# A change to a kernel

A Trainium2 kernel in raw Bass. Each change is traced through the code before it is run; then its result is given, and at the end why.

## The inputs

From the reference program:

~~~python
kernel_name = 'mk_seq_preln_d1_jaxref_r4_3d0f44'
_drawn_inputs = setup_inputs
def setup_inputs(seed: int=0):
    np.random.seed(seed)
    _w = jnp.asarray
    def _L0_attn_setup():
        import jax, jax.numpy as jnp
        import numpy as np
        HIDDEN = 1024
        NUM_HEADS = 32
        HEAD_DIM = HIDDEN // NUM_HEADS
        def _fp8_roundtrip(x):
            return x.astype(jnp.float8_e4m3fn).astype(jnp.float32)
        key = jax.random.key(seed)
        ks = jax.random.split(key, 10)
        B, S = (2, 1024)
        hidden_states = jax.random.normal(ks[0], (B, S, HIDDEN), dtype=jnp.float32)
        scale = 0.02
        def lin(kw, kb):
            w = jax.random.normal(kw, (HIDDEN, HIDDEN), dtype=jnp.float32) * scale
            b = jax.random.normal(kb, (HIDDEN,), dtype=jnp.float32) * scale
            return (w, b)
        wq, bq = lin(ks[1], ks[2])
        wk, bk = lin(ks[3], ks[4])
        wv, bv = lin(ks[5], ks[6])
        wl, bl = lin(ks[7], ks[8])
        wq, bq = (_fp8_roundtrip(wq), _fp8_roundtrip(bq))
        wk, bk = (_fp8_roundtrip(wk), _fp8_roundtrip(bk))
        wv, bv = (_fp8_roundtrip(wv), _fp8_roundtrip(bv))
        return {'hidden_states': hidden_states, 'wq': wq, 'bq': bq, 'wk': wk, 'bk': bk, 'wv': wv, 'bv': bv, 'wl': wl, 'bl': bl}
    _L0_attn_in = _L0_attn_setup()
    def _L0_ffn_setup():
        import jax, jax.numpy as jnp
        import numpy as np
        B, S, D_IN, D_OUT = (2, 512, 1024, 1024)
        E, K, R = (8, 2, 16)
        SCALING = 32.0 / 16.0
        key = jax.random.key(seed)
        ks = jax.random.split(key, 6)
        x = jax.random.normal(ks[0], (B, S, D_IN), dtype=jnp.float32)
        gate_w = jax.random.normal(ks[1], (E, D_IN), dtype=jnp.float32) * 0.02
        base_w = jax.random.normal(ks[2], (D_OUT, D_IN), dtype=jnp.float32) * 0.02
        base_b = jax.random.normal(ks[3], (D_OUT,), dtype=jnp.float32) * 0.02
        lora_A = jax.random.normal(ks[4], (E, R, D_IN), dtype=jnp.float32) * 0.02
        lora_B = jax.random.normal(ks[5], (E, D_OUT, R), dtype=jnp.float32) * 0.02
        return {'x': x, 'gate_w': gate_w, 'base_w': base_w, 'base_b': base_b, 'lora_A': lora_A, 'lora_B': lora_B}
    _L0_ffn_in = _L0_ffn_setup()
    _d = {'L0_attn_hidden_states': _L0_attn_in['hidden_states'], 'L0_attn_wq': _L0_attn_in['wq'], 'L0_attn_bq': _L0_attn_in['bq'], 'L0_attn_wk': _L0_attn_in['wk'], 'L0_attn_bk': _L0_attn_in['bk'], 'L0_attn_wv': _L0_attn_in['wv'], 'L0_attn_bv': _L0_attn_in['bv'], 'L0_attn_wl': _L0_attn_in['wl'], 'L0_attn_bl': _L0_attn_in['bl'], 'L0_ffn_gate_w': _L0_ffn_in['gate_w'], 'L0_ffn_base_w': _L0_ffn_in['base_w'], 'L0_ffn_base_b': _L0_ffn_in['base_b'], 'L0_ffn_lora_A': _L0_ffn_in['lora_A'], 'L0_ffn_lora_B': _L0_ffn_in['lora_B']}
    _x0 = _d['L0_attn_hidden_states']
    _d['L0_attn_hidden_states'] = jax.random.normal(jax.random.fold_in(jax.random.key(seed), 1), (2, 2048, 1024), dtype=_x0.dtype)
    del _x0
    return _d
def setup_inputs(seed=0):
    import zlib
    import numpy as np
    out = dict(_drawn_inputs(seed))
    spreads = {}
    factors = {'L0_attn_bq': 31.796, 'L0_attn_bk': 25.72, 'L0_attn_bv': 8.0, 'L0_ffn_base_b': 3.589}
    for name, (base, spread) in spreads.items():
        noise = np.random.default_rng([zlib.crc32(name.encode()), seed]).standard_normal(out[name].shape)
        drawn = base * np.exp(spread * noise) if base else spread * noise
        out[name] = jnp.asarray(drawn.astype(out[name].dtype))
    for name, factor in factors.items():
        out[name] = (out[name] * factor).astype(out[name].dtype)
    return out
~~~

## The kernel

This version passes the check below. Parts that the changes do not touch are left out, as marked.

~~~python
from contextlib import ExitStack
import concourse.bass as bass
from concourse import mybir
P = 128
QD = 32
NQ = P // QD
HID = 1024
HEADS = 32
HD = HID // HEADS
assert HD == QD and HEADS == QD
KC = HID // P
HALF = 512
NB = HID // HALF
EXPERTS = 8
RANK = 16
ER = EXPERTS * RANK
AG = ER + EXPERTS
# ... lines 18 to 20 left out
W_SCALE_EXP = 14
SCORE_SCALE = 1.0 / float(HD) ** 0.5
ALU = mybir.AluOpType
ACT = mybir.ActivationFunctionType
AX = mybir.AxisListType
F32 = mybir.dt.float32
F16 = mybir.dt.float16
I32 = mybir.dt.int32
# ... lines 29 to 34 stand in the diff
        def sb(name, shape, dt=F32):
            return ctx.enter_context(nc.sbuf_tensor(name, shape, dt))
        def ps(name, shape, dt=F32):
# ... lines 38 to 45 stand in the diff
        bias = {g: sb(f"bias_{g}", [P, HID]) for g in GROUPS}
        ident = sb("ident", [P, P])
        expert_no = sb("expert_no", [P, EXPERTS])
# ... lines 49 to 55 stand in the diff
        w_clamped = sb("w_clamped", [P, NG])
        w_exp = sb("w_exp", [P, NG], I32)
        w_scale_bits = sb("w_scale_bits", [P, NG], I32)
        w_undo_bits = sb("w_undo_bits", [P, NG], I32)
        w_scale = w_scale_bits[:, :].bitcast(F32)
        w_undo = w_undo_bits[:, :].bitcast(F32)
        lora_scale0 = sb("lora_scale0", [P, 1])
        lora_scale = sb("lora_scale", [P, 1])
        block_diag_len = QD * P
        work = sb("work", [P, block_diag_len + 9 * HID])
        at = [0]
        def carve(n):
# ... lines 68 to 75 stand in the diff
        soft = carve(HID)
        pt = carve(HID)
        assert at[0] == KC * HID
        ld = carve(HID)
        xn = carve(HID)
# ... lines 81 to 89 stand in the diff
        turned3 = turned.rearrange("p (t c) -> p t c", t=QD)
        x_hi = sb("x_hi", [P, KC, P], F16)
        x_lo = sb("x_lo", [P, KC, P], F16)
        x2_hi = sb("x2_hi", [P, KC, P], F16)
        x2_lo = sb("x2_lo", [P, KC, P], F16)
        low = sb("low", [P, ER])
        low_t = sb("low_t", [P, P])
        stats = sb("stats", [P, 2, 2, 6])
# ... lines 98 to 104 left out
        logits = sb("logits", [P, EXPERTS])
# ... lines 106 to 109 left out
        e2 = sb("e2", [P, 1])
        e_sum = sb("e_sum", [P, 1])
        w1 = sb("w1", [P, 1])
        w2 = sb("w2", [P, 1])
        hot1 = sb("hot1", [P, EXPERTS])
        hot2 = sb("hot2", [P, EXPERTS])
        w_full = sb("w_full", [P, EXPERTS])
        acc = [ps(f"acc{i}", [P, HALF]) for i in range(3)]
        turn_ps = ps("turn_ps", [P, HID])
        attn_ps = ps("attn_ps", [P, HID])
        low_ps = ps("low_ps", [P, HALF])
        w_loaded = [sem(f"w_loaded{k}") for k in range(KC)]
        ag_loaded = sem("ag_loaded")
        const_loaded = sem("const_loaded")
        ident_zero = sem("ident_zero")
        consts_set = sem("consts_set")
        sum_chunk = sem("sum_chunk")
        max_part = sem("max_part")
        max_all = sem("max_all")
        scale_step = sem("scale_step")
        scale_ready = sem("scale_ready")
# ... lines 131 to 136 stand in the diff
        flag_ready = sem("flag_ready")
        w_lo_done = sem("w_lo_done")
        diag_zero = sem("diag_zero")
        lora_scaled = sem("lora_scaled")
        ld_loaded = sem("ld_loaded")
        res_loaded = sem("res_loaded")
        y_stored = sem("y_stored")
        mv1 = sem("mv1")
        var1 = sem("var1")
        root1 = sem("root1")
        rstd1 = sem("rstd1")
        xn1_ready = sem("xn1_ready")
# ... lines 149 to 151 left out
        k_acc = sem("k_acc")
        q_acc = sem("q_acc")
        v_acc = sem("v_acc")
        k_biased = sem("k_biased")
        q_biased = sem("q_biased")
        v_biased = sem("v_biased")
# ... lines 158 to 179 left out
        x2t_done = sem("x2t_done")
# ... lines 181 to 188 left out
        e_summed = sem("e_summed")
        w1_ready = sem("w1_ready")
        w2_ready = sem("w2_ready")
        hots_ready = sem("hots_ready")
        full_ready = sem("full_ready")
        low_ready = sem("low_ready")
        low_turned = sem("low_turned")
        lowt_ready = sem("lowt_ready")
# ... lines 197 to 202 stand in the diff
            return ap[bass.ds(t * P, P), :]
        def pipeline(eng, step, tail):
            step(0, prev=False, nxt=True)
            with eng.Fori(1, T - 1) as t:
                step(t, prev=True, nxt=True)
            step(T - 1, prev=True, nxt=False)
            tail(T)
# ... lines 210 to 229 stand in the diff
                sp.wait_ge(base_free, 2 * p + 4)
                sp.dma_start(rows(out, p), y).then_inc(y_stored, 16)
            def step(t, prev, nxt):
                if prev and nxt:
                    sp.wait_ge(xn1_ready, t + 1)
                    sp.dma_start(ld, rows(x, t + 1)).then_inc(ld_loaded, 16)
                if prev:
                    sp.wait_ge(x1_ready, t)
                    sp.dma_start(res, rows(x, t)).then_inc(res_loaded, 16)
                    store(t - 1)
            pipeline(sp, step, lambda t: store(t - 1))
            sp.wait_ge(y_stored, 16 * (T + 1))
        @block.gpsimd
        def _(pool):
            def root(t, i, mv_ready, var_ready, root_ready, rstd_ready):
                pool.wait_ge(mv_ready, t + 1)
                nc.gpsimd.tensor_tensor(var[:, i:i + 1], mv[:, i, 1:2], eps[:, :], ALU.add).then_inc(var_ready, 1)
                pool.wait_ge(var_ready, t + 1)
                nc.gpsimd.tensor_tensor(root_var[:, i:i + 1], var[:, i:i + 1], pow_half[:, :],
                                        ALU.pow).then_inc(root_ready, 1)
                pool.wait_ge(root_ready, t + 1)
                nc.gpsimd.tensor_tensor(rstd[:, i:i + 1], root_var[:, i:i + 1], x_scale[:, :],
                                        ALU.mult).then_inc(rstd_ready, 1)
            nc.gpsimd.memset(ident[:, :], 0.0).then_inc(ident_zero, 1)
            pool.wait_ge(ident_zero, 1)
            nc.gpsimd.affine_select(out=ident[:, :], in_=ident[:, :], compare_op=ALU.not_equal, fill=1.0, base=0,
                                    pattern=[[-1, P]], channel_multiplier=1).then_inc(consts_set, 1)
            for e in range(EXPERTS):
                nc.gpsimd.memset(expert_no[:, e:e + 1], float(e)).then_inc(consts_set, 1)
            nc.gpsimd.memset(eps[:, :], LN_EPS).then_inc(consts_set, 1)
            nc.gpsimd.memset(pow_half[:, :], -0.5).then_inc(consts_set, 1)
            nc.gpsimd.memset(x_scale[:, :], 2.0 ** X_SCALE_EXP).then_inc(consts_set, 1)
# ... lines 262 to 271 stand in the diff
            def base_bias(p):
# ... lines 273 to 279 stand in the diff
            def step(t, prev, nxt):
                if nxt:
                    pool.wait_ge(xn1_ready, t + 1)
                    root(t + 1, 0, mv1, var1, root1, rstd1)
                if prev:
                    norm2(t - 1)
                pool.drain()
                pool.wait_ge(diag_zero, 1)
                pool.wait_ge(qt_ready, t + 1)
                if prev:
                    pool.wait_ge(ctx_acc, t)
                spread(qdiag_ready)
                if prev:
                    base_bias(t - 1)
                else:
                    pool.wait_ge(lo_flagged, 1)
                    nc.gpsimd.partition_all_reduce(lo_flag_all[:, :], lo_flag[:, :], P, RMAX).then_inc(lo_reduced, 1)
                pool.drain()
                pool.wait_ge(diag_zero, 1)
                pool.wait_ge(vt_ready, t + 1)
                pool.wait_ge(scored, t + 1)
                spread(vdiag_ready)
            def tail(t):
                norm2(t - 1)
                base_bias(t - 1)
# ... lines 305 to 318 stand in the diff
                    act.wait_ge(done, 2 * t + h + 1)
                    c = KC // 2
                    nc.scalar.copy(dst[:, h * c:(h + 1) * c, :],
# ... lines 322 to 334 stand in the diff
                nc.scalar.activation(e2[:, :], gap[:, :], ACT.Exp).then_inc(e2_ready, 1)
            def low_copy(p):
                act.wait_ge(low_turned, p + 1)
                nc.scalar.copy(low_t[:, :], low_ps[:, 0:P]).then_inc(lowt_ready, 1)
            def step(t, prev, nxt):
                act.wait_ge(qt_ready, t + 1)
# ... lines 341 to 346 stand in the diff
                if nxt:
                    act.wait_ge(v_acc, 2 * t + 2)
                    rows_hi(t + 1, x_hi, xt_done, xhi_ready)
                if prev:
                    low_copy(t - 1)
                act.wait_ge(shifted, t + 1)
                nc.scalar.activation(soft, soft, ACT.Exp, scale=SCORE_SCALE).then_inc(exped, 1)
                act.wait_ge(vt_ready, t + 1)
                act.wait_ge(scored, t + 1)
                spread(vdiag_ready)
            def tail(t):
                rows_hi(t - 1, x2_hi, x2t_done, x2hi_ready)
                gate_exp(t - 1)
                low_copy(t - 1)
            pipeline(act, step, tail)
        @block.vector
# ... lines 363 to 369 stand in the diff
                dve.wait_ge(max_all, j + 1)
                nc.vector.tensor_scalar(w_clamped[:, j:j + 1], w_max[:, j:j + 1], 2.0 ** -90, None,
                                        ALU.max).then_inc(scale_step, 1)
                dve.wait_ge(scale_step, 2 * j + 1)
                nc.vector.tensor_single_scalar(w_exp[:, j:j + 1], w_clamped[:, j:j + 1].bitcast(I32), 0x7F800000,
                                               ALU.bitwise_and).then_inc(scale_step, 1)
                dve.wait_ge(scale_step, 2 * j + 2)
                nc.vector.tensor_scalar(w_scale_bits[:, j:j + 1], w_exp[:, j:j + 1], -1.0,
                                        float((W_SCALE_EXP + 254) << 23), ALU.mult, ALU.add).then_inc(scale_ready, 1)
                nc.vector.tensor_scalar(w_undo_bits[:, j:j + 1], w_exp[:, j:j + 1],
# ... lines 380 to 417 stand in the diff
            def ln_stats(i, src, mean_ready):
                for h in range(2):
                    nc.vector.bn_stats(stats[:, i, h, :], src[:, h * HALF:(h + 1) * HALF])
                dve.drain()
                nc.vector.bn_aggr(mv[:, i, :], stats[:, i, :, :].rearrange("p a b -> p (a b)")).then_inc(mean_ready, 1)
            def normalise(t, i, src, rstd_ready, ready):
                dve.wait_ge(rstd_ready, t + 1)
                nc.vector.tensor_scalar(xn, src, mv[:, i, 0:1], rstd[:, i:i + 1], ALU.subtract,
                                        ALU.mult).then_inc(ready, 1)
            def rows_lo(t, dst, hi, hi_ready, ready):
                c = KC // 2
                for h in range(2):
                    dve.wait_ge(hi_ready, 2 * t + h + 1)
                    nc.vector.tensor_tensor(dst[:, h * c:(h + 1) * c, :],
                                            turn_ps[:, h * HALF:(h + 1) * HALF].rearrange("p (k n) -> p k n", k=c),
                                            hi[:, h * c:(h + 1) * c, :], ALU.subtract).then_inc(ready, 1)
            def add_bias(t, n, g, j, bank, acc_done, biased):
                dve.wait_ge(acc_done, 2 * t + n + 1)
                s = slice(n * HALF, (n + 1) * HALF)
                nc.vector.scalar_tensor_tensor(out=ev[:, s], in0=acc[bank][:, :], scalar=w_undo[:, j:j + 1],
                                               in1=bias[g][:, s], op0=ALU.mult, op1=ALU.add).then_inc(biased, 1)
            ev_heads = ev.rearrange("p (h d) -> p h d", h=HEADS)
            dve.wait_ge(ld_loaded, 16)
# ... lines 441 to 453 stand in the diff
                dve.wait_ge(best_ready, p + 1)
                nc.vector.tensor_tensor(gap[:, :], best[:, 1:2], best[:, 0:1], ALU.subtract).then_inc(gap_ready, 1)
                nc.vector.max_index(best_at[:, :], best[:, :], logits[:, :]).then_inc(best_found, 1)
                dve.wait_ge(best_found, p + 1)
                nc.vector.tensor_copy(best_no[:, :], best_at[:, :]).then_inc(no_ready, 1)
                dve.wait_ge(e2_ready, p + 1)
                nc.vector.tensor_scalar(e_sum[:, :], e2[:, :], 1.0, None, ALU.add).then_inc(e_summed, 1)
                dve.wait_ge(e_summed, p + 1)
                nc.vector.reciprocal(w1[:, :], e_sum[:, :]).then_inc(w1_ready, 1)
                dve.wait_ge(w1_ready, p + 1)
                nc.vector.tensor_tensor(w2[:, :], e2[:, :], w1[:, :], ALU.mult).then_inc(w2_ready, 1)
                dve.wait_ge(no_ready, p + 1)
                nc.vector.tensor_scalar(hot1[:, :], expert_no[:, :], best_no[:, 0:1], w1[:, 0:1], ALU.is_equal,
                                        ALU.mult).then_inc(hots_ready, 1)
                dve.wait_ge(w2_ready, p + 1)
                nc.vector.tensor_scalar(hot2[:, :], expert_no[:, :], best_no[:, 1:2], w2[:, 0:1], ALU.is_equal,
                                        ALU.mult).then_inc(hots_ready, 1)
                dve.wait_ge(hots_ready, 2 * p + 2)
                nc.vector.tensor_tensor(w_full[:, :], hot1[:, :], hot2[:, :], ALU.add).then_inc(full_ready, 1)
                dve.wait_ge(full_ready, p + 1)
                nc.vector.scalar_tensor_tensor(
                    out=low[:, :].rearrange("p (e r) -> p e r", e=EXPERTS),
                    in0=acc[0][:, 0:ER].rearrange("p (e r) -> p e r", e=EXPERTS), scalar=lora_scale[:, 0:1],
                    in1=w_full[:, :].unsqueeze(2).to_broadcast([P, EXPERTS, RANK]),
                    op0=ALU.mult, op1=ALU.mult).then_inc(low_ready, 1)
            def finish(p, n):
                s = slice(n * HALF, (n + 1) * HALF)
# ... lines 481 to 487 stand in the diff
                nc.vector.transpose(ev_heads, attn_ps[:, :].rearrange("p (t h) -> p h t", t=QD)
                                    ).then_inc(ctx_turned, 1)
                dve.wait_ge(ctx_turned, p + 1)
                dve.wait_ge(res_loaded, 16 * (p + 1))
                dve.wait_ge(base_free, 2 * p + 2)
                nc.vector.tensor_tensor(x1, ev, res, ALU.add).then_inc(x1_ready, 1)
                dve.wait_ge(x1_ready, p + 1)
            def norm2(p):
# ... lines 496 to 506 stand in the diff
                nc.vector.transpose(kt.rearrange("p (t h) -> p h t", t=QD), ev_heads).then_inc(kt_ready, 1)
                dve.wait_ge(kt_ready, t + 1)
# ... lines 509 to 519 stand in the diff
                nc.vector.transpose(turned.rearrange("p (t h) -> p h t", t=QD), ev_heads).then_inc(qt_ready, 1)
# ... lines 521 to 537 stand in the diff
                                    ev.rearrange("p (h d) -> p d h", h=HEADS)).then_inc(vt_ready, 1)
                dve.wait_ge(vt_ready, t + 1)
                if prev:
                    gating(t - 1)
                if nxt:
                    dve.wait_ge(v_acc, 2 * t + 2)
                    rows_lo(t + 1, x_lo, x_hi, xhi_ready, xlo_ready)
                if not prev:
                    flag_low_parts()
                dve.wait_ge(scored, t + 1)
                scores = attn_ps[:, :].rearrange("p (t c) -> p t c", t=QD)
                s3 = soft.rearrange("p (t c) -> p t c", t=QD)
                nc.vector.tensor_reduce(top[:, :], scores, AX.X, ALU.max).then_inc(top_ready, 1)
# ... lines 551 to 558 stand in the diff
                nc.vector.reciprocal(inv[:, :], den[:, :]).then_inc(inv_ready, 1)
# ... lines 560 to 565 stand in the diff
                nc.vector.transpose(pt, soft).then_inc(pt_ready, 1)
                if prev:
                    finish(t - 1, 1)
                else:
                    publish_flag()
                dve.wait_ge(pt_ready, t + 1)
            def tail(t):
                attention_end(t - 1)
                ln_stats(1, x1, mv2)
                norm2(t - 1)
                rows_lo(t - 1, x2_lo, x2_hi, x2hi_ready, x2lo_ready)
                gating(t - 1)
                dve.wait_ge(y_stored, 16 * t)
                finish(t - 1, 0)
                finish(t - 1, 1)
            pipeline(dve, step, tail)
        @block.tensor
        def _(pe):
            pe.wait_ge(consts_set, EXPERTS + 4)
            def turn_rows(t, xn_ready, done):
                pe.wait_ge(xn_ready, t + 1)
                for k in range(KC):
                    mm = nc.tensor.transpose(turn_ps[:, k * P:(k + 1) * P], xn[:, k * P:(k + 1) * P], ident[:, :])
                    if k % (KC // 2) == KC // 2 - 1:
                        mm.then_inc(done, 1)
            def attend_one(moving, i):
                return nc.tensor.matmul(attn_ps[:, i * QD:(i + 1) * QD], diag[:, i, :],
                                        moving[:, i * QD:(i + 1) * QD], start=True, stop=True)
            def project(t, g, n, bank, done, any_low, moving=None, first=0, attended=None):
                cols = slice(n * HALF, (n + 1) * HALF)
                dst = acc[bank][:, :]
                for k in range(KC):
                    nc.tensor.matmul(dst, x_hi[:, k, :], w_hi[g][:, k, cols], start=(k == 0), stop=False)
                    if moving is not None:
                        attend_one(moving, first + k)
                if any_low is None:
                    for k in range(KC):
                        nc.tensor.matmul(dst, x_hi[:, k, :], w_lo[g][:, k, cols], start=False, stop=False)
                else:
                    with pe.If(any_low > 0):
                        for k in range(KC):
                            nc.tensor.matmul(dst, x_hi[:, k, :], w_lo[g][:, k, cols], start=False, stop=False)
                for k in range(KC):
                    mm = nc.tensor.matmul(dst, x_lo[:, k, :], w_hi[g][:, k, cols], start=False, stop=(k == KC - 1))
                    if k == KC - 1:
                        mm.then_inc(done, 1)
                    if moving is not None:
# ... lines 613 to 618 stand in the diff
                dst = acc[0][:, 0:AG]
                for k in range(KC):
                    nc.tensor.matmul(dst, x2_hi[:, k, :], ag_hi[:, k, :], start=(k == 0), stop=False)
                    nc.tensor.matmul(dst, x2_hi[:, k, :], ag_lo[:, k, :], start=False, stop=False)
                    mm = nc.tensor.matmul(dst, x2_lo[:, k, :], ag_hi[:, k, :], start=False, stop=(k == KC - 1))
                mm.then_inc(ag_acc, 1)
            def turn_low(p):
                pe.wait_ge(low_ready, p + 1)
                nc.tensor.transpose(low_ps[:, 0:P], low[:, :], ident[:, :]).then_inc(low_turned, 1)
            def dense(n, moving=None, tokens=range(0)):
                cols = slice(n * HALF, (n + 1) * HALF)
                dst = acc[1 + n][:, :]
                parts = ((x2_hi, w_hi["base"]), (x2_hi, w_lo["base"]), (x2_lo, w_hi["base"]))
# ... lines 632 to 639 left out
            def dense_lora(p):
                pe.wait_ge(lowt_ready, p + 1)
                for n in range(NB):
                    nc.tensor.matmul(acc[1 + n][:, :], low_t[:, :], lora_up[:, n * HALF:(n + 1) * HALF],
                                     start=False, stop=True).then_inc(base_acc, 1)
            def context_ready(p):
                pe.wait_ge(vdiag_ready, NQ * (p + 1))
                pe.wait_ge(pt_ready, p + 1)
            turn_rows(0, xn1_ready, xt_done)
            any_low = [None]
            def step(t, prev, nxt):
# ... lines 651 to 657 stand in the diff
                if prev:
                    pe.wait_ge(base_free, 2 * t - 1)
                    context_ready(t - 1)
                project(t, "k", 1, 1, k_acc, any_low[0], moving=pt if prev else None)
# ... lines 662 to 679 stand in the diff
                if nxt:
                    if prev:
                        pe.wait_ge(x2lo_ready, 2 * t)
                    turn_rows(t + 1, xn1_ready, xt_done)
                pe.wait_ge(kt_ready, t + 1)
                pe.wait_ge(qdiag_ready, NQ * (t + 1))
                if prev:
                    pe.wait_ge(ctx_turned, t)
                    pe.wait_ge(v_biased, 2 * t + 1)
                    dense(0, kt, range(3 * KC))
                    turn_low(t - 1)
                    pe.wait_ge(v_biased, 2 * t + 2)
                    dense(1, kt, range(3 * KC, QD))
                    dense_lora(t - 1)
                else:
# ... lines 695 to 700 stand in the diff
                context_ready(t - 1)
                for i in range(QD):
                    small = attend_one(pt, i)
                small.then_inc(ctx_acc, 1)
                turn_rows(t - 1, xn2_ready, x2t_done)
                pe.wait_ge(low_ready, t - 1)
                experts(t - 1)
# ... lines 708 to 713 left out
def kernel(**inputs):
# ... lines 715 to 720 left out
    B, S, D = x.shape
    arrays = {
# ... lines 723 to 725 left out
        "agT_dram": np.concatenate([get("L0_ffn_lora_A").reshape(ER, D).T, get("L0_ffn_gate_w").T], axis=1),
        "lora_b_dram": get("L0_ffn_lora_B").transpose(0, 2, 1).reshape(ER, D),
# ... lines 728 to 731 left out
    args = [nc.dram_tensor(n, a.shape, mybir.dt.from_np(a.dtype), kind="ExternalInput").ap()
# ... lines 733 to 737 left out
~~~

## The check

Each version is built for the chip and then run in the instruction-level simulator with its race detector on. The run must end, and the outputs must be finite and agree with the reference within bounds. A version can fail by a data race, a semaphore race, a deadlock, NaN or inf, wrong values, a read of memory that it has not written, or a refusal by the build. The simulator fills memory that was never written with NaN and refuses most reads of bytes that still belong to an earlier tile.

## Change 1, to the kernel above

~~~diff
--- before.py
+++ after.py
@@ -29,6 +29,8 @@
 U32 = mybir.dt.uint32
 RMAX = bass.bass_isa.ReduceOp.max
 GROUPS = ("k", "q", "v", "base")
+MATRICES = ("k", "ag", "q", "v", "base")
+K_, AG_, Q_, V_, BASE_ = range(len(MATRICES))
 def block_kernel(nc, x, wT, agT, lora_b, biases, out):
     T = x.shape[0] // P
     with ExitStack() as ctx:
@@ -38,8 +40,12 @@
             return ctx.enter_context(nc.psum_tensor(name, shape, dt))
         def sem(name):
             return ctx.enter_context(nc.semaphore(name))
-        w_hi = {g: sb(f"w_hi_{g}", [P, KC, HID], F16) for g in GROUPS}
-        w_lo = {g: sb(f"w_lo_{g}", [P, KC, HID], F16) for g in GROUPS}
+        w_hi = {g: sb(f"w_hi_{g}", [P, KC, HID], F16) for g in ("k", "q")}
+        w_lo = {g: sb(f"w_lo_{g}", [P, KC, HID], F16) for g in ("k", "q")}
+        v_parts = sb("v_parts", [P, 2, KC, HID], F16)
+        base_parts = sb("base_parts", [P, KC, 2, HID], F16)
+        w_hi["v"], w_lo["v"] = v_parts[:, 0, :, :], v_parts[:, 1, :, :]
+        w_hi["base"], w_lo["base"] = base_parts[:, :, 0, :], base_parts[:, :, 1, :]
         ag_hi = sb("ag_hi", [P, KC, AG], F16)
         ag_lo = sb("ag_lo", [P, KC, AG], F16)
         lora_up = sb("lora_up", [P, HID])
@@ -49,7 +55,7 @@
         eps = sb("eps", [P, 1])
         pow_half = sb("pow_half", [P, 1])
         x_scale = sb("x_scale", [P, 1])
-        NG = len(GROUPS) + 1
+        NG = len(MATRICES)
         w_chunk_sum = sb("w_chunk_sum", [P, NG, KC])
         w_part_max = sb("w_part_max", [P, NG])
         w_max = sb("w_max", [P, NG])
@@ -68,8 +74,6 @@
             at[0] += n
             return work[:, at[0] - n:at[0]]
         stage = work[:, 0:KC * HID].rearrange("p (k n) -> p k n", k=KC)
-        ag_stage = work[:, 0:KC * AG].rearrange("p (k n) -> p k n", k=KC)
-        AG_CHUNKS = -(-KC * AG // HID)
         diag = carve(block_diag_len).rearrange("p (t c) -> p t c", t=QD)
         res = carve(HID)
         x1 = carve(HID)
@@ -81,9 +85,21 @@
         ev = carve(HID)
         kt = carve(HID)
         turned = carve(HID)
+        ag_stage = work[:, at[0] - 2 * HID:at[0] - 2 * HID + KC * AG].rearrange("p (k n) -> p k n", k=KC)
+        assert KC * AG <= 2 * HID
+        q_stage = v_parts[:, :, :, :].rearrange("p a k n -> p (a k n)").bitcast(F32).rearrange(
+            "p (k n) -> p k n", k=KC)
+        base_slots = base_parts[:, :, :, :].rearrange("p k a n -> p (k a n)").bitcast(F32).rearrange(
+            "p (k n) -> p k n", k=KC)
+        HK = KC // 2
+        staged = {"k": [stage[:, k, :] for k in range(KC)],
+                  "ag": [ag_stage[:, k, :] for k in range(KC)],
+                  "q": [q_stage[:, k, :] for k in range(KC)],
+                  "v": [stage[:, k, :] for k in range(KC)],
+                  "base": [base_slots[:, HK + k, :] if k < HK else stage[:, k, :] for k in range(KC)]}
+        order = {g: [*range(KC)] if g in ("ag", "base") else [*range(HK, KC), *range(HK)] for g in MATRICES}
         y = kt
-        lo_bits = sb("lo_bits", [P, 3])
-        lo_float = sb("lo_float", [P, 1])
+        lo_top = sb("lo_top", [P, 1])
         lo_flag = sb("lo_flag", [P, 1])
         lo_flag_all = sb("lo_flag_all", [P, 1])
         lo_flag_int = sb("lo_flag_int", [P, 1], I32)
@@ -131,6 +147,7 @@
         undo_ready = sem("undo_ready")
         w_hi_act = sem("w_hi_act")
         w_hi_dve = sem("w_hi_dve")
+        lo_squared = sem("lo_squared")
         lo_step = sem("lo_step")
         lo_flagged = sem("lo_flagged")
         lo_reduced = sem("lo_reduced")
@@ -197,6 +214,7 @@
         base_acc = sem("base_acc")
         base_free = sem("base_free")
         block = ctx.enter_context(nc.Block())
+        ACT_QUADRANTS, POOL_QUADRANTS = (0, 1, 2), (3,)
         ACT_HI = 5
         n_split = NG * KC
         def rows(ap, t):
@@ -210,20 +228,24 @@
         @block.sync
         def _(sp):
             sp.dma_start(ld, rows(x, 0)).then_inc(ld_loaded, 16)
-            for j in range(len(GROUPS)):
-                for k in range(KC):
-                    if j:
-                        sp.wait_ge(w_lo_done, (j - 1) * KC + k + 1)
-                    sp.dma_start(stage[:, k, :], wT[j, k * P:(k + 1) * P, :]).then_inc(w_loaded[k], 16)
-                if j == 0:
-                    for b, g in enumerate(GROUPS):
-                        sp.dma_start(bias[g][:, :], biases[b:b + 1, :].to_broadcast([P, HID])).then_inc(
-                            const_loaded, 16)
-                    sp.dma_start(lora_up[:, :], lora_b).then_inc(const_loaded, 16)
-                    sp.wait_ge(xn1_ready, 1)
-                    sp.dma_start(ld, rows(x, 1)).then_inc(ld_loaded, 16)
-            sp.wait_ge(w_lo_done, (len(GROUPS) - 1) * KC + AG_CHUNKS)
+            def load(g):
+                src = wT[GROUPS.index(g)]
+                for k in order[g]:
+                    if g == "v":
+                        sp.wait_ge(w_lo_done, order["k"].index(k) + 1)
+                    elif g == "base" and k >= HK:
+                        sp.wait_ge(w_lo_done, V_ * KC + order["v"].index(k) + 1)
+                    sp.dma_start(staged[g][k], src[k * P:(k + 1) * P, :]).then_inc(w_loaded[k], 16)
+            load("k")
             sp.dma_start(ag_stage, agT.rearrange("(k p) n -> p k n", p=P)).then_inc(ag_loaded, 16)
+            load("q")
+            for b, g in enumerate(GROUPS):
+                sp.dma_start(bias[g][:, :], biases[b:b + 1, :].to_broadcast([P, HID])).then_inc(const_loaded, 16)
+            sp.dma_start(lora_up[:, :], lora_b).then_inc(const_loaded, 16)
+            sp.wait_ge(xn1_ready, 1)
+            sp.dma_start(ld, rows(x, 1)).then_inc(ld_loaded, 16)
+            load("v")
+            load("base")
             sp.wait_ge(w_lo_done, n_split)
             sp.dma_start(res, rows(x, 0)).then_inc(res_loaded, 16)
             def store(p):
@@ -262,10 +284,12 @@
             pool.wait_ge(consts_set, EXPERTS + 4)
             root(0, 0, mv1, var1, root1, rstd1)
             for j in range(NG):
+                if j == BASE_:
+                    pool.wait_ge(w_lo_done, BASE_ * KC)
+                    nc.gpsimd.memset(diag, 0.0).then_inc(diag_zero, 1)
+                    pool.drain()
                 pool.wait_ge(max_part, j + 1)
                 nc.gpsimd.partition_all_reduce(w_max[:, j:j + 1], w_part_max[:, j:j + 1], P, RMAX).then_inc(max_all, 1)
-            pool.wait_ge(w_lo_done, n_split)
-            nc.gpsimd.memset(diag, 0.0).then_inc(diag_zero, 1)
             pool.wait_ge(const_loaded, 16 * (len(GROUPS) + 1))
             def norm2(p):
                 root(p, 1, mv2, var2, root2, rstd2)
@@ -273,7 +297,7 @@
                 pool.wait_ge(xn2_ready, p + 1)
                 nc.gpsimd.tensor_tensor(x1, x1, bias["base"][:, :], ALU.add).then_inc(x1_biased, 1)
             def spread(ready):
-                for g in (2, 3):
+                for g in POOL_QUADRANTS:
                     s = slice(g * QD, (g + 1) * QD)
                     nc.gpsimd.tensor_copy(diag[s, :, s], turned3[s, :, :]).then_inc(ready, 1)
                     pool.drain()
@@ -305,14 +329,26 @@
             pipeline(pool, step, tail)
         @block.scalar
         def _(act):
-            def prepare(j, staged, hi, loaded, count):
-                for k in range(KC):
-                    act.wait_ge(loaded[k], count)
-                    nc.scalar.activation(hi[:, k, :], staged[:, k, :], ACT.Abs,
+            magnitudes = [part[:, :, :].rearrange("p k n -> p (k n)") for part in (x2_hi, x2_lo)]
+            def sums(g):
+                j = MATRICES.index(g)
+                for i, k in enumerate(order[g]):
+                    if g == "ag":
+                        act.wait_ge(ag_loaded, 16)
+                    else:
+                        act.wait_ge(w_loaded[k], 16 * (GROUPS.index(g) + 1))
+                    n = j * KC + i
+                    if n >= 2:
+                        act.wait_ge(sum_chunk, n - 1)
+                    nc.scalar.activation(magnitudes[n % 2][:, 0:staged[g][k].shape[-1]], staged[g][k], ACT.Abs,
                                          accum_out=w_chunk_sum[:, j, k:k + 1]).then_inc(sum_chunk, 1)
+            def high_parts(g, hi):
+                j = MATRICES.index(g)
                 act.wait_ge(scale_ready, j + 1)
-                for k in range(ACT_HI):
-                    nc.scalar.activation(hi[:, k, :], staged[:, k, :], ACT.Copy,
+                for k in order[g][:ACT_HI]:
+                    if g == "base" and k >= HK:
+                        act.wait_ge(w_lo_done, BASE_ * KC + k - HK + 1)
+                    nc.scalar.activation(hi[:, k, :], staged[g][k], ACT.Copy,
                                          scale=w_scale[:, j:j + 1]).then_inc(w_hi_act, 1)
             def rows_hi(t, dst, done, ready):
                 for h in range(2):
@@ -322,13 +358,14 @@
                                    turn_ps[:, h * HALF:(h + 1) * HALF].rearrange("p (k n) -> p k n", k=c)
                                    ).then_inc(ready, 1)
             def spread(ready):
-                for g in (0, 1):
+                for g in ACT_QUADRANTS:
                     s = slice(g * QD, (g + 1) * QD)
                     nc.scalar.copy(diag[s, :, s], turned3[s, :, :]).then_inc(ready, 1)
             rows_hi(0, x_hi, xt_done, xhi_ready)
-            for j, g in enumerate(GROUPS):
-                prepare(j, stage, w_hi[g], w_loaded, 16 * (j + 1))
-            prepare(NG - 1, ag_stage, ag_hi, [ag_loaded] * KC, 16)
+            for g in ("k", "ag", "q", "v"):
+                sums(g)
+                high_parts(g, ag_hi if g == "ag" else w_hi[g])
+            sums("base")
             act.wait_ge(diag_zero, 1)
             def gate_exp(p):
                 act.wait_ge(gap_ready, p + 1)
@@ -341,6 +378,8 @@
                 if prev:
                     act.wait_ge(ctx_acc, t)
                 spread(qdiag_ready)
+                if not prev:
+                    high_parts("base", w_hi["base"])
                 if prev:
                     rows_hi(t - 1, x2_hi, x2t_done, x2hi_ready)
                     gate_exp(t - 1)
@@ -363,7 +402,8 @@
         def _(dve):
             nc.vector.memset(low[:, :], 0.0).then_inc(base_free, 2)
             nc.vector.memset(logits[:, :], 0.0).then_inc(y_stored, 16)
-            def prepare(j, staged, hi, lo):
+            def prepare(g, hi, lo):
+                j = MATRICES.index(g)
                 dve.wait_ge(sum_chunk, KC * (j + 1))
                 nc.vector.tensor_reduce(w_part_max[:, j:j + 1], w_chunk_sum[:, j, :], AX.X,
                                         ALU.max).then_inc(max_part, 1)
@@ -380,38 +420,33 @@
                                         float((W_SCALE_EXP + X_SCALE_EXP) << 23), None, ALU.subtract
                                         ).then_inc(undo_ready, 1)
                 dve.wait_ge(scale_ready, j + 1)
-                for k in range(ACT_HI, KC):
-                    nc.vector.tensor_scalar(hi[:, k, :], staged[:, k, :], w_scale[:, j:j + 1], None,
-                                            ALU.mult).then_inc(w_hi_dve, 1)
-                for k in range(KC):
-                    if k < ACT_HI:
-                        dve.wait_ge(w_hi_act, j * ACT_HI + k + 1)
+                if g == "v":
+                    dve.wait_ge(w_lo_done, V_ * KC)
+                for i, k in enumerate(order[g]):
+                    if g == "base" and k >= HK:
+                        dve.wait_ge(w_lo_done, BASE_ * KC + k - HK + 1)
+                    if i < ACT_HI:
+                        dve.wait_ge(w_hi_act, j * ACT_HI + i + 1)
                     else:
-                        dve.wait_ge(w_hi_dve, j * (KC - ACT_HI) + k - ACT_HI + 1)
-                    nc.vector.scalar_tensor_tensor(out=lo[:, k, :], in0=staged[:, k, :],
+                        nc.vector.tensor_scalar(hi[:, k, :], staged[g][k], w_scale[:, j:j + 1], None,
+                                                ALU.mult).then_inc(w_hi_dve, 1)
+                        dve.wait_ge(w_hi_dve, j * (KC - ACT_HI) + i - ACT_HI + 1)
+                    nc.vector.scalar_tensor_tensor(out=lo[:, k, :], in0=staged[g][k],
                                                    scalar=w_scale[:, j:j + 1], in1=hi[:, k, :], op0=ALU.mult,
                                                    op1=ALU.subtract).then_inc(w_lo_done, 1)
-            def prepare_group(g):
-                j = GROUPS.index(g)
-                prepare(j, stage, w_hi[g], w_lo[g])
-            def prepare_experts():
-                prepare(NG - 1, ag_stage, ag_hi, ag_lo)
-                dve.wait_ge(undo_ready, NG)
-                nc.vector.tensor_tensor(lora_scale0[:, :], w_undo[:, NG - 1:NG], w_scale[:, NG - 2:NG - 1],
+            def lora_scaling():
+                nc.vector.tensor_tensor(lora_scale0[:, :], w_undo[:, AG_:AG_ + 1], w_scale[:, BASE_:BASE_ + 1],
                                         ALU.mult).then_inc(lora_scaled, 1)
                 dve.wait_ge(lora_scaled, 1)
                 nc.vector.tensor_scalar(lora_scale[:, :], lora_scale0[:, :], 2.0 ** X_SCALE_EXP * LORA_SCALING,
                                         None, ALU.mult).then_inc(lora_scaled, 1)
                 dve.wait_ge(lora_scaled, 2)
             def flag_low_parts():
-                for j, g in enumerate(("k", "q", "v")):
-                    nc.vector.tensor_reduce(lo_bits[:, j:j + 1],
-                                            w_lo[g][:, :, :].rearrange("p k n -> p (k n)").bitcast(I32), AX.X,
-                                            ALU.max, apply_absolute_value=True).then_inc(lo_step, 1)
-                dve.wait_ge(lo_step, 3)
-                nc.vector.tensor_reduce(lo_float[:, :], lo_bits[:, :], AX.X, ALU.max).then_inc(lo_step, 1)
-                dve.wait_ge(lo_step, 4)
-                nc.vector.tensor_scalar(lo_flag[:, :], lo_float[:, :], 0.0, None, ALU.not_equal).then_inc(lo_flagged, 1)
+                dve.wait_ge(lo_squared, 1)
+                nc.vector.tensor_reduce(lo_top[:, :], low_ps[:, 0:P], AX.X, ALU.max,
+                                        apply_absolute_value=True).then_inc(lo_step, 1)
+                dve.wait_ge(lo_step, 1)
+                nc.vector.tensor_scalar(lo_flag[:, :], lo_top[:, :], 0.0, None, ALU.not_equal).then_inc(lo_flagged, 1)
             def publish_flag():
                 dve.wait_ge(lo_reduced, 1)
                 nc.vector.tensor_copy(lo_flag_int[:, :], lo_flag_all[:, :]).then_inc(flag_ready, 1)
@@ -441,13 +476,14 @@
             ln_stats(0, ld, mv1)
             normalise(0, 0, ld, rstd1, xn1_ready)
             rows_lo(0, x_lo, x_hi, xhi_ready, xlo_ready)
-            prepare_group("k")
-            prepare_group("q")
+            prepare("k", w_hi["k"], w_lo["k"])
+            prepare("ag", ag_hi, ag_lo)
+            prepare("q", w_hi["q"], w_lo["q"])
             dve.wait_ge(const_loaded, 16 * (len(GROUPS) + 1))
             dve.wait_ge(consts_set, EXPERTS + 4)
             def gating(p):
                 dve.wait_ge(ag_acc, p + 1)
-                nc.vector.tensor_scalar(logits[:, :], acc[0][:, ER:AG], w_undo[:, NG - 1:NG], None,
+                nc.vector.tensor_scalar(logits[:, :], acc[0][:, ER:AG], w_undo[:, AG_:AG_ + 1], None,
                                         ALU.mult)
                 dve.drain()
                 nc.vector.max(best[:, :], logits[:, :]).then_inc(best_ready, 1)
@@ -481,7 +517,7 @@
                 if n == 0:
                     dve.wait_ge(x1_biased, p + 1)
                 dve.wait_ge(base_acc, 2 * p + n + 1)
-                nc.vector.scalar_tensor_tensor(out=y[:, s], in0=acc[1 + n][:, :], scalar=w_undo[:, NG - 2:NG - 1],
+                nc.vector.scalar_tensor_tensor(out=y[:, s], in0=acc[1 + n][:, :], scalar=w_undo[:, BASE_:BASE_ + 1],
                                                in1=x1[:, s], op0=ALU.mult, op1=ALU.add).then_inc(base_free, 1)
             def attention_end(p):
                 dve.wait_ge(ctx_acc, p + 1)
@@ -496,11 +532,11 @@
                 dve.wait_ge(xt_done, 2 * p + 2)
                 normalise(p, 1, x1, rstd2, xn2_ready)
             def step(t, prev, nxt):
-                add_bias(t, 0, "k", 0, 0, k_acc, k_biased)
+                add_bias(t, 0, "k", K_, 0, k_acc, k_biased)
                 if nxt:
                     dve.wait_ge(ld_loaded, 16 * (t + 2))
                     ln_stats(0, ld, mv1)
-                add_bias(t, 1, "k", 0, 1, k_acc, k_biased)
+                add_bias(t, 1, "k", K_, 1, k_acc, k_biased)
                 dve.wait_ge(k_biased, 2 * t + 2)
                 if prev:
                     dve.wait_ge(y_stored, 16 * t)
@@ -509,11 +545,11 @@
                 if prev:
                     attention_end(t - 1)
                 else:
-                    prepare_group("v")
-                add_bias(t, 0, "q", 1, 2, q_acc, q_biased)
+                    prepare("v", w_hi["v"], w_lo["v"])
+                add_bias(t, 0, "q", Q_, 2, q_acc, q_biased)
                 if prev:
                     ln_stats(1, x1, mv2)
-                add_bias(t, 1, "q", 1, 0, q_acc, q_biased)
+                add_bias(t, 1, "q", Q_, 0, q_acc, q_biased)
                 dve.wait_ge(q_biased, 2 * t + 2)
                 if prev:
                     dve.wait_ge(vdiag_ready, NQ * t)
@@ -521,17 +557,18 @@
                 if prev:
                     norm2(t - 1)
                 else:
-                    prepare_group("base")
-                    prepare_experts()
+                    normalise(1, 0, ld, rstd1, xn1_ready)
+                    prepare("base", w_hi["base"], w_lo["base"])
+                    dve.wait_ge(undo_ready, NG)
+                    lora_scaling()
                 dve.wait_ge(qt_ready, t + 1)
-                add_bias(t, 0, "v", 2, 1, v_acc, v_biased)
+                add_bias(t, 0, "v", V_, 1, v_acc, v_biased)
                 if prev:
                     rows_lo(t - 1, x2_lo, x2_hi, x2hi_ready, x2lo_ready)
-                if nxt:
-                    if prev:
-                        dve.wait_ge(x2t_done, 2 * t)
+                if prev and nxt:
+                    dve.wait_ge(x2t_done, 2 * t)
                     normalise(t + 1, 0, ld, rstd1, xn1_ready)
-                add_bias(t, 1, "v", 2, 2, v_acc, v_biased)
+                add_bias(t, 1, "v", V_, 2, v_acc, v_biased)
                 dve.wait_ge(v_biased, 2 * t + 2)
                 dve.wait_ge(qdiag_ready, NQ * (t + 1))
                 nc.vector.transpose(turned.rearrange("p (t d) -> p d t", t=QD),
@@ -551,8 +588,6 @@
                 dve.wait_ge(top_ready, t + 1)
                 nc.vector.tensor_tensor(s3, scores, top[:, :].unsqueeze(2).to_broadcast([P, QD, QD]),
                                         ALU.subtract).then_inc(shifted, 1)
-                if prev:
-                    finish(t - 1, 0)
                 dve.wait_ge(exped, t + 1)
                 nc.vector.tensor_reduce(den[:, :], s3, AX.X, ALU.add).then_inc(den_ready, 1)
                 dve.wait_ge(den_ready, t + 1)
@@ -560,6 +595,8 @@
                 dve.wait_ge(inv_ready, t + 1)
                 nc.vector.tensor_tensor(s3, s3, inv[:, :].unsqueeze(2).to_broadcast([P, QD, QD]),
                                         ALU.mult).then_inc(prob_ready, 1)
+                if prev:
+                    finish(t - 1, 0)
                 dve.wait_ge(prob_ready, t + 1)
                 if prev:
                     dve.wait_ge(ctx_acc, t)
@@ -613,6 +650,14 @@
                         small = attend_one(moving, first + KC + k)
                 if attended is not None:
                     small.then_inc(attended, 1)
+            def square_low_parts(g):
+                for k in range(KC):
+                    for c in range(HID // P):
+                        part = w_lo[g][:, k, c * P:(c + 1) * P]
+                        mm = nc.tensor.matmul(low_ps[:, 0:P], part, part, start=(g == "k" and k == 0 and c == 0),
+                                              stop=(g == "v" and k == KC - 1 and c == HID // P - 1))
+                if g == "v":
+                    mm.then_inc(lo_squared, 1)
             def experts(p):
                 pe.wait_ge(x2hi_ready, 2 * p + 2)
                 pe.wait_ge(x2lo_ready, 2 * p + 2)
@@ -651,7 +696,7 @@
                 pe.wait_ge(xhi_ready, 2 * t + 2)
                 pe.wait_ge(xlo_ready, 2 * t + 2)
                 if not prev:
-                    pe.wait_ge(w_lo_done, KC)
+                    pe.wait_ge(w_lo_done, (K_ + 1) * KC)
                 else:
                     pe.wait_ge(q_biased, 2 * t)
                 project(t, "k", 0, 0, k_acc, any_low[0])
@@ -662,18 +707,23 @@
                 if prev:
                     pe.wait_ge(base_free, 2 * t)
                 else:
-                    pe.wait_ge(w_lo_done, 2 * KC)
+                    pe.wait_ge(w_lo_done, (Q_ + 1) * KC)
                 project(t, "q", 0, 2, q_acc, any_low[0], moving=pt if prev else None, first=2 * KC,
                         attended=ctx_acc if prev else None)
                 pe.wait_ge(k_biased, 2 * t + 2)
                 project(t, "q", 1, 0, q_acc, any_low[0])
                 if not prev:
-                    pe.wait_ge(w_lo_done, 3 * KC)
+                    square_low_parts("k")
+                    square_low_parts("q")
+                if not prev:
+                    pe.wait_ge(w_lo_done, (V_ + 1) * KC)
                 project(t, "v", 0, 1, v_acc, any_low[0])
                 if prev:
                     turn_rows(t - 1, xn2_ready, x2t_done)
                 pe.wait_ge(q_biased, 2 * t + 1)
                 project(t, "v", 1, 2, v_acc, any_low[0])
+                if not prev:
+                    square_low_parts("v")
                 if prev:
                     pe.wait_ge(q_biased, 2 * t + 2)
                     experts(t - 1)
@@ -695,6 +745,7 @@
                     for i in range(QD):
                         small = attend_one(kt, i)
                     small.then_inc(scored, 1)
+                    pe.wait_ge(w_lo_done, n_split)
                     pe.wait_ge(flag_ready, 1)
                     any_low[0] = pe.value_load(lo_flag_int[0:1, 0:1], min_val=0, max_val=1)
             def tail(t):
~~~

### Trace

1. Hunks in order.
   - Names: `MATRICES`, indices K_=0, AG_=1, Q_=2, V_=3, BASE_=4.
   - `v_parts` and `base_parts` replace four equal-sized weight tensors. NG stays 5.
   - `ag_stage` moves to kt/turned, `q_stage` lies over `v_parts`, `base_slots` over `base_parts`; `staged` and `order` are new. `lo_top` replaces two small tensors; `lo_squared` is a new semaphore.
   - SP: `load(g)` with fewer waits on `w_lo_done`.
   - Pool: diag memset moves into the all-reduce loop at j=4; spread covers one quadrant.
   - ACT: sums and high parts are split, Abs results go to x2_hi/x2_lo, base high parts move into step 0, spread covers three quadrants.
   - DVE: `prepare` is reordered, `normalise(1, ...)` moves ahead of base preparation, the flag is read from `low_ps`, `finish(t-1, 0)` moves later.
   - PE: `square_low_parts` accumulates in `low_ps`; waits are renumbered, and `n_split` is awaited before the flag is loaded.

2. Space and views. `work` is 4096+9·1024 = 13 HID. The carves end at 13, so `ag_stage` starts at 11 HID and needs 8·136 = 1088 ≤ 2048 columns. Two fp16 planes of 8·1024 equal 8·1024 fp32, so both bitcasts fit. Net growth is nil.

3. Can kt overwrite ag data still being read? DVE runs `prepare("ag", ag_hi, ag_lo)` before the pipeline, and its lo operations await ACT's high parts. The kt transpose comes later on DVE behind k_acc, and behind `prepare("q")`, whose work is chained through semaphores. The reads are over by then.

4. Base slots. Base k=0..3 sits in slots 4..7 and writes slots 0..3. Writing slot 4 awaits `BASE_ * KC + k - HK + 1` = 33, the lo part of k=0 that read slot 4; slot 7 awaits 36. Both ACT and DVE carry this wait, so the overlay holds. Base k=4..7 loads into stage chunks 4..7 after w_lo_done 25..28, and v's order starts with 4,5,6,7, so those counts name the right chunks.

5. v over q. DVE awaits `w_lo_done, V_ * KC` = 24 before touching v_parts. ACT's v high parts await scale_ready 4, which comes from `prepare("v")` after q's lo operations on DVE's FIFO queue. That chain runs through several later DVE completions; no closer fault is shown there.

6. DMA semaphores. `load("k")` issues eight DMAs, each adding 16 to `w_loaded[k]`; then `load("q")` issues eight more on the same semaphores, with only the ag DMA between and no wait. Before, matrix j=1 awaited `w_lo_done, (j - 1) * KC + k + 1`. Now ACT's `act.wait_ge(w_loaded[k], 16)` for k stands while q's increments can be arriving too. The Trainium skill's DMA page says each engine of a DMA posts its own +1, so two DMAs in flight on one semaphore let a wait for 16 pass on a mixture. Whether the two overlap depends on the schedule: with k's loads queued first, a mixture is possible but not forced. This is a possible semaphore race.

7. Counts. w_hi_act runs in the order k, ag, q, v, base, five each, matching `j * ACT_HI + i + 1`; w_hi_dve uses three each. sum_chunk 8(j+1) matches ACT's order. PE awaits 8, 24, 32, which are the ends of k, q and v. No count is out.

8. Scratch Abs. Chunk n writes half n%2 after sum_chunk ≥ n-1, so the earlier user of that half (n-2) has finished. x2_hi/x2_lo are really used only from step 1 on.

9. Low squares. k's first matmul in `low_ps` has start set, the rest accumulate, and the v group ends with `lo_squared`. Other banks are interleaved, and `turn_low` comes later behind the flag. The diagonal sums squares, so it is nonzero where a low part has a nonzero square that survives; the `tensor_reduce` reads 128 columns that were all written.

10. Now the moved normalise. In step 0 DVE runs `normalise(1, 0, ld, rstd1, xn1_ready)`, whose first line is `dve.wait_ge(rstd_ready, t + 1)` with t=1, hence rstd1 ≥ 2. Who raises rstd1 to 2? Pool's `root(0, 0, mv1, var1, root1, rstd1)` gives 1. The second comes from `root(t + 1, 0, mv1, var1, root1, rstd1)` in Pool's `step(0)`, inside `pipeline(pool, step, tail)`.

11. What must Pool pass first? Its loop over j in 0..4, each with `pool.wait_ge(max_part, j + 1)`. Trips 0, 1 and 2 are fed by prepare k, ag, q; trip 3 by prepare v, earlier in DVE's step 0. On trip 4 it awaits w_lo_done 32, which v supplies, zeroes diag, then awaits max_part 5. That fifth increment is the tensor_reduce in `prepare("base", ...)`, which DVE issues after the normalise on its one in-order queue.

12. So DVE awaits rstd1=2 from Pool, and Pool awaits max_part=5 from DVE. Is there another source? The Pool lines from the first root to `pipeline` show no earlier root(1), and ACT and PE never increment rstd1. In the earlier version DVE ran `prepare_group("base")` and `prepare_experts()` before normalise, so Pool left its loop first. The swap closes a cycle on every schedule. ACT then stops at diag_zero or scale_ready 5, PE at qdiag_ready, SP at w_lo_done.

13. Remaining places. Pool quadrants 1 plus ACT quadrants 3 still give NQ=4 increments. `finish(t-1, 0)` placed later touches only y and the bank of acc[1]. base_free still follows its order, and PE's `base_free, 2 * t - 1` is met by it.

14. Weighing. The wait cycle in step 0 (steps 10 to 12) is certain. The mixed increments on `w_loaded` (step 6) come earlier in time but depend on overlap and on how strictly the detector counts DMAs of one queue. The forecast is that the run hangs, with DVE stuck on rstd1 and Pool on max_part; a semaphore race is the second candidate.

Verdict before the run: it deadlocks (chance of passing: 3 in 100).

### Result

The version failed with a semaphore race.

~~~text
SemaphoreRace: Activation (I-285) waits for semaphore $104 w_loaded4 >= 16, which can be met by SP (I-53) (incremented it to 16) and also by SP (I-62) (incremented it to 32): on hardware the wait may pass after either.
~~~

## Trying a fix

Step 6 found it: `w_loaded4` gets 16 from SP I-53 (k) and 32 from I-62 (q), while Activation I-285 awaits 16. q, v and early base loads overlap likewise, so each matrix needs its own eight. Steps 10 to 12's hidden cycle needs `root(1, ...)` before Pool's fifth `max_part` wait.

~~~diff
--- before.py
+++ after.py
@@ -135,5 +135,5 @@
         attn_ps = ps("attn_ps", [P, HID])
         low_ps = ps("low_ps", [P, HALF])
-        w_loaded = [sem(f"w_loaded{k}") for k in range(KC)]
+        w_loaded = {g: [sem(f"w_loaded_{g}{k}") for k in range(KC)] for g in GROUPS}
         ag_loaded = sem("ag_loaded")
         const_loaded = sem("const_loaded")
@@ -236,5 +236,5 @@
                     elif g == "base" and k >= HK:
                         sp.wait_ge(w_lo_done, V_ * KC + order["v"].index(k) + 1)
-                    sp.dma_start(staged[g][k], src[k * P:(k + 1) * P, :]).then_inc(w_loaded[k], 16)
+                    sp.dma_start(staged[g][k], src[k * P:(k + 1) * P, :]).then_inc(w_loaded[g][k], 16)
             load("k")
             sp.dma_start(ag_stage, agT.rearrange("(k p) n -> p k n", p=P)).then_inc(ag_loaded, 16)
@@ -289,4 +289,6 @@
                     nc.gpsimd.memset(diag, 0.0).then_inc(diag_zero, 1)
                     pool.drain()
+                    pool.wait_ge(xn1_ready, 1)
+                    root(1, 0, mv1, var1, root1, rstd1)
                 pool.wait_ge(max_part, j + 1)
                 nc.gpsimd.partition_all_reduce(w_max[:, j:j + 1], w_part_max[:, j:j + 1], P, RMAX).then_inc(max_all, 1)
@@ -303,5 +305,5 @@
                     pool.drain()
             def step(t, prev, nxt):
-                if nxt:
+                if prev and nxt:
                     pool.wait_ge(xn1_ready, t + 1)
                     root(t + 1, 0, mv1, var1, root1, rstd1)
@@ -337,5 +339,5 @@
                         act.wait_ge(ag_loaded, 16)
                     else:
-                        act.wait_ge(w_loaded[k], 16 * (GROUPS.index(g) + 1))
+                        act.wait_ge(w_loaded[g][k], 16)
                     n = j * KC + i
                     if n >= 2:
~~~

Each load semaphore now has one DMA, so its wait for 16 has one source. Row 1's statistics precede `prepare("v")`, so Pool can raise `rstd1` to 2 before `max_part` 5 is needed, and step 0 no longer repeats that root. The new risks are 24 more semaphores against the 256 on the core, of which some are reserved, and a hidden race in the overlays of q by v or ag by kt; the former should fit, the latter looks ordered. Chance of passing: 77 in 100.

The patched version passed the check.

The run confirms that separate load semaphores together with the moved root pass; neither hunk was tested alone, and the patched version was not run on a chip. The patch cures the race and keeps the early loads and the early normalise. "each matrix needs its own eight" is false: `ag` keeps `ag_loaded`, and v could share k's, since each v load waits for the lo part of k's same chunk. The cost is 24 more semaphores.

## Why change 1 failed

Between DMAs, an increment that a wait does not count must be ordered after that wait, or after the increments it counted. Before the change, `sp.wait_ge(w_lo_done, (j - 1) * KC + k + 1)` did that while it guarded reuse of `stage`. With q in `q_stage` that line went, and nothing replaced it. On a chip, which was not tried, ACT could sum a chunk that has not fully landed.

The trace in hindsight. Step 6 found the pair and the missing wait, but step 14 went wrong: "depend on overlap and on how strictly the detector counts DMAs of one queue". The printed code orders q's increment after neither ACT's wait nor k's increment, on any schedule, and that wait comes before the hang, so step 6 should have ranked first. Step 6 also missed v against q, and base chunks 0 to 3, which load with no `w_lo_done` wait of their own, against ACT's wait for 48 on v.

The second fault, the cycle of steps 10 to 12, follows from the printed lines; no run reached the hang. The patched version lacks it: Pool runs `root(1, 0, mv1, var1, root1, rstd1)` before its last `max_part` wait, and `if prev and nxt:` stops a repeat.

Step 12 leaves ACT's place open and misplaces PE. `diag_zero` is raised before Pool's wait for `max_part` 5, so ACT would pass it and stop at `scale_ready` 5. PE would stop at `turn_rows(t + 1, xn1_ready, xt_done)`, which stands before its `qdiag_ready` wait. Step 13 says that `finish(t-1, 0)` touches only y and the bank of acc[1]; it also reads `x1[:, s]`, and the passing run keeps it in its later place.

To carry over. When a change moves a DMA destination and drops the buffer-reuse wait, check whether that wait also kept two loads on one semaphore apart. If the earlier wait does not count the later increment, and nothing else orders that increment after the wait, or after the increments that the wait counted, it is a race whether or not the transfers overlap.
